# A change to a kernel

A Trainium2 kernel in raw Bass. Each change is traced through the code before it is run; then its result is given, and at the end why.

## The inputs

From the reference program:

~~~python
kernel_name = 'mk_lm_tower_d1_tok_ids512_r4_0ba816'
~~~

The reference program's inputs, by name, type and shape:

~~~text
x: int32 [8, 1024]
L0_tok_w: float32 [50257, 128]
L0_attn_Wq: float32 [128, 128]
L0_attn_Wk: float32 [128, 128]
L0_attn_Wv: float32 [128, 128]
L0_attn_Wo: float32 [128, 128]
L0_ffn_gate_w: float32 [64, 128]
L0_ffn_w1: float32 [64, 128, 64]
L0_ffn_w3: float32 [64, 128, 64]
L0_ffn_w2: float32 [64, 64, 128]
L0_ffn_sw1: float32 [128, 128]
L0_ffn_sw3: float32 [128, 128]
L0_ffn_sw2: float32 [128, 128]
~~~

## The kernel

This version passes the check below. Parts that the changes do not touch are left out, as marked.

~~~python
from contextlib import ExitStack
import concourse.bass as bass
from concourse import mybir
F32, BF16, I32, U32 = mybir.dt.float32, mybir.dt.bfloat16, mybir.dt.int32, mybir.dt.uint32
ALU = mybir.AluOpType
ACT = mybir.ActivationFunctionType
AX = mybir.AxisListType
P = 128
HEADS, HD = 8, 16
PAIRS = HEADS // 2
# ... lines 11 to 17 stand in the diff
GATHER, NORM1, PROJ, SCORE, VALUE, _, OUTP, NORM2, GATE, ROUTE, SCATTER = range(11)
def lm_tower(nc, x, tok_w, Wq, Wk, Wv, Wo, gate_w, w1, w3, w2, sw1, sw3, sw2, out):
    BATCH, SEQ = x.shape
    E, D, H = w1.shape
    TILES = BATCH * SEQ // P
    SEQ_TILES = SEQ // P
    LOOPS = TILES // DEPTH - HEAD_ROUNDS
    EPAIRS = E // 2
    SLOTS = E * CAP
    VW = 2 * HD + 1
# ... lines 28 to 32 left out
    with ctx:
        def sb(name, shape, dt=F32):
            return ctx.enter_context(nc.sbuf_tensor(name, shape, dt))
        def sem(name):
            return ctx.enter_context(nc.semaphore(name))
        ident = sb("ident", [P, P])
# ... lines 39 to 49 stand in the diff
        zeros = sb("zeros", [P, 1024])
        raw = sb("raw", [P, 4, P])
        wo_perm = sb("wo_perm", [P, P])
        raw_gate = sb("raw_gate", [E, P])
        WqT, WkT, WvT, WoT = (sb(n, [P, P]) for n in ("WqT", "WkT", "WvT", "WoT"))
        gateT = sb("gateT", [P, E])
        shared13 = sb("shared13", [P, 2, P])
        shared2 = sb("shared2", [P, P])
        ids_i = sb("ids_i", [TILES, P], I32)
        ids_f = sb("ids_f", [TILES, P])
        idsT = sb("idsT", [P, TILES])
# ... lines 61 to 66 stand in the diff
        st1, st2 = sb("st1", [P, 6]), sb("st2", [P, 6])
        mv = sb("mv", [P, 2, 2, 2])
# ... lines 69 to 94 stand in the diff
        w2s = sb("w2s", [P, DEPTH, P])
        xsT = sb("xsT", [P, 2, 4 * P])
        silu = sb("silu", [P, 2, 4, H])
# ... lines 98 to 105 left out
        silu3 = [xsT[:, 0, :], xsT[:, 1, :]]
        hT3 = [prob[:, 0, 0, :], prob[:, 0, 1, :]]
        acc = [prob[:, 1, 0, :], prob[:, 1, 1, :]]
# ... lines 109 to 116 stand in the diff
        p_q, p_k, p_log = ps[:, 6, 0:P], ps[:, 6, P:2 * P], ps[:, 6, 2 * P:2 * P + E]
        p_wo, p_rank = ps[:, 7, 0:P], ps[:, 7, P:P + E]
        p_o = ps[:, 7, 0:2 * PAIRS * VW]
        consts_ready = sem("consts_ready")
        pool_setup = sem("pool_setup")
        dve_setup = sem("dve_setup")
        weights_in = sem("weights_in")
        ids_in = sem("ids_in")
        shared_in = sem("shared_in")
        setup_T = sem("setup_T")
        zeroed = sem("zeroed")
# ... lines 128 to 148 stand in the diff
        xsT_done, xsT_ready = sem("xsT_done"), sem("xsT_ready")
        up_done, silu_ready, hid_ready = sem("up_done"), sem("silu_ready"), sem("hid_ready")
        hidT_done, hidT_ready = sem("hidT_done"), sem("hidT_ready")
        y_done, y_ready = sem("y_done"), sem("y_ready")
        y_out = [sem(f"y_out{r}") for r in range(DEPTH)]
        slots_now, slots_taken = sem("slots_now"), sem("slots_taken")
        y_got = [sem(f"y_got{r}") for r in range(2 * DEPTH)]
# ... lines 156 to 167 stand in the diff
        def live(t):
            return not isinstance(t, int) or 0 <= t < TILES
        def past(t, lag):
            return not isinstance(t, int) or t >= lag
# ... lines 172 to 181 left out
        def tile_cols(t, n=P):
            return bass.ds(t * n, n)
# ... lines 184 to 197 left out
        def _(sp):
# ... lines 199 to 203 left out
            rows = P * 1024 // D
# ... lines 205 to 262 left out
            for b in range(2):
                sp.wait_ge(stored[b], CREDIT + 16 * (TILES // (2 * DEPTH)))
            sp.wait_ge(zeroed, 16 * (N_ZERO + 1))
        @block.gpsimd
        def _(pool):
            done = [0]
            def link(ins):
                done[0] += 1
                ins.then_inc(pool_setup, 1)
                pool.wait_ge(pool_setup, done[0])
            pool.memset(zeros[:, :], 0.0).then_inc(consts_ready, 1)
            link(pool.memset(ident[:, :], 0.0))
            link(pool.affine_select(out=ident[:, :], in_=ident[:, :], compare_op=ALU.not_equal, fill=1.0, base=0,
                                    pattern=[[-1, P]], channel_multiplier=1))
            link(pool.memset(onesb[:, :], 1.0))
            link(pool.affine_select(out=before[:, :], in_=onesb[:, :], compare_op=ALU.is_ge, fill=0.0, base=-1,
                                    pattern=[[1, P]], channel_multiplier=-1))
            link(pool.memset(masks[:, :], 0.0))
            for half in range(2):
# ... lines 282 to 298 stand in the diff
                t, q, r = place(i, u, GATHER)
                if live(t):
                    pool.wait_ge(id_picked, t + 1)
                    if past(t, DEPTH):
                        pool.wait_ge(xn_ready, t - DEPTH + 1)
# ... lines 304 to 331 stand in the diff
                    pool.indirect_dma_start(out=hg[:, r, :], out_offset=None, in_=tok_w[:, :],
                                            in_offset=bass.IndirectOffsetOnAxis(ap=row_id[:, r:r + 1], axis=0)
                                            ).then_inc(gathered[r], 16)
                t, q, r = place(i, u, SCATTER)
# ... lines 336 to 344 left out
            with pool.Fori(0, TILES // (2 * DEPTH)) as g:
                for b in range(2):
                    pool.wait_ge(slots_now, 2 * g + b + 1)
                    pool.wait_ge(ysel_free, CREDIT + 2 * g + b)
                    pool.tensor_tensor(slot_now[:, b, :], slot_next[:, b, :], zero_i[:, :], ALU.add).then_inc(slots_taken, 1)
# ... lines 350 to 359 left out
        def _(pe):
            pe.wait_ge(pool_setup, N_POOL_SETUP)
            pe.wait_ge(weights_in, 16 * N_WEIGHTS)
            for n in range(3):
                pe.transpose(ps[:, 0, n * P:(n + 1) * P], raw[:, n, :], ident[:, :])
            pe.transpose(ps[:, 2, 0:E], raw_gate[:, :], ident[0:E, 0:E]).then_inc(setup_T, 1)
            pe.wait_ge(dve_setup, 2)
# ... lines 367 to 399 stand in the diff
                f, _, fr = place(i, u, OUTP)
                g, _, gr = place(i, u, GATE)
                h, _, hr = place(i, u, ROUTE)
                if live(c - 1):
                    pe.wait_ge(qk_ready, c)
# ... lines 405 to 411 stand in the diff
                    mm.then_inc(fold_done, 1)
                if live(c):
                    pe.wait_ge(xn_ready, c + 1)
                    pe.transpose(p_xT, xn[:, cr % 2, :], ident[:, :]).then_inc(xT_done, 1)
                if live(g):
# ... lines 417 to 433 stand in the diff
                    pe.wait_ge(mix_ready, f + 1)
                if live(c):
                    cur = xnT[:, W + (cr % 2) * P:W + (cr % 2) * P + P]
                    pe.matmul(p_q, WqT[:, :], cur, start=True, stop=True)
                    pe.matmul(p_k, WkT[:, :], cur, start=True, stop=True).then_inc(qk_done, 1)
# ... lines 439 to 483 stand in the diff
                    pe.wait_ge(xs_in[r], 16 * (q + 1))
                    if past(j, 2):
                        pe.wait_ge(xsT_ready, j - 1)
                    for s in range(4):
                        mm = pe.transpose(ps[:, r % 2, s * P:(s + 1) * P], xs[:, r, s * P:(s + 1) * P], ident[:, :])
                    mm.then_inc(xsT_done, 1)
                j, q, r = pair_place(i, u, 1)
                if pair_live(j):
# ... lines 492 to 495 left out
                    for s in range(4):
                        mm = pe.matmul(ps[:, 2 + r % 2, s * P:(s + 1) * P], xsT[:, r % 2, s * P:(s + 1) * P],
                                       w13[:, r, s // 2, :, :], start=True, stop=True)
                    mm.then_inc(up_done, 1)
                j, q, r = pair_place(i, u, 2)
                if pair_live(j):
# ... lines 502 to 504 left out
                    for n in range(2):
                        mm = pe.transpose(ps[:, 4, n * P:(n + 1) * P],
# ... lines 507 to 509 left out
                if pair_live(j):
# ... lines 511 to 513 left out
                    for n in range(2):
                        for e in range(2):
                            rows = slice(e * H, (e + 1) * H)
                            c = (r % 2) * 2 * P + n * P
                            mm = pe.matmul(ps[:, 5 + e, c:c + P], hidT[rows, r % 2, n * P:(n + 1) * P],
# ... lines 519 to 525 left out
            with pe.Fori(0, TILES // (2 * DEPTH)) as g:
                for b in range(2):
                    pe.wait_ge(hT3_ready, CREDIT + 2 * g + b)
                    cols = bass.ds((2 * g + b) * (DEPTH * P), DEPTH * P)
                    for n in range(2):
                        mm = pe.matmul(ps[:, n, :], shared13[:, n, :], x2T_all[:, cols], start=True, stop=True)
# ... lines 532 to 534 left out
                    for n in range(DEPTH):
                        mm = pe.matmul(ps[:, 2, n * P:(n + 1) * P], hT3[b][:, n * P:(n + 1) * P], shared2[:, :],
# ... lines 537 to 539 left out
        def _(dve):
            done = [0]
            def link(ins):
                done[0] += 1
                ins.then_inc(dve_setup, 1)
                dve.wait_ge(dve_setup, done[0])
            dve.wait_ge(weights_in, 16 * N_WEIGHTS)
            dve.wait_ge(ids_in, 16)
            link(dve.tensor_copy(wo_perm[:, :].rearrange("o (a b d) -> o a b d", a=2, b=PAIRS),
                                 raw[:, 3, :].rearrange("o (b a d) -> o a b d", a=2, b=PAIRS)))
            link(dve.tensor_copy(ids_f[:, :], ids_i[:, :]))
            dve.wait_ge(setup_T, 1)
            for n, wT in enumerate((WqT, WkT, WvT)):
                link(dve.tensor_copy(wT[:, :], ps[:, 0, n * P:(n + 1) * P]))
            link(dve.tensor_copy(gateT[:, :], ps[:, 2, 0:E]))
            dve.wait_ge(setup_T, 2)
# ... lines 556 to 653 stand in the diff
                    dve.wait_ge(rank_done, h + 1)
                if live(t):
                    dve.wait_ge(wo_done, t + 1)
                    dve.wait_ge(res_saved[r], 16 * (q + 1))
                    dve.tensor_tensor(hres[:, tile_cols(t)], p_wo, hres[:, tile_cols(t)], ALU.add).then_inc(res_ready, 1)
# ... lines 659 to 698 stand in the diff
                j, q, r = pair_place(i, u, 1)
                if pair_live(j):
                    b = r % 2
                    up = ps[:, 2 + b, :].rearrange("p (s a h) -> p s a h", s=4, a=2)
                    dve.wait_ge(silu_ready, j + 1)
                    if past(j, 2):
                        dve.wait_ge(hidT_done, j - 1)
                    dve.tensor_tensor(hid[:, b, :, :, :].rearrange("p n e h -> p e n h"),
                                      up[:, :, 1, :].rearrange("p (e n) h -> p e n h", e=2),
                                      silu[:, b, :, :].rearrange("p (e n) h -> p e n h", e=2),
                                      ALU.mult).then_inc(hid_ready, 1)
                j, q, r = pair_place(i, u, 3)
                if pair_live(j):
# ... lines 712 to 714 left out
                    dve.tensor_copy(ys[:, r, 0:2 * P], ps[:, 5, (r % 2) * 2 * P:(r % 2 + 1) * 2 * P]).then_inc(y_ready, 1)
# ... lines 716 to 722 left out
            with dve.Fori(0, TILES // (2 * DEPTH)) as g:
                for b in range(2):
# ... lines 725 to 729 left out
                    for n in range(DEPTH):
# ... lines 731 to 734 left out
                        dve.tensor_tensor(a, ps[:, 2, n * P:(n + 1) * P], hres[:, tile_cols(t)], ALU.add).then_inc(comb, 1)
                        dve.wait_ge(y_got[m], 32 * (g + 1))
                        for k in range(2):
                            dve.wait_ge(comb, CREDIT + c + k + 1)
                            ins = dve.scalar_tensor_tensor(a, ysel[:, m, k, :], gain_all[:, bass.ds(2 * t + k, 1)], a,
                                                           ALU.mult, ALU.add).then_inc(comb, 1)
                    dve.wait_ge(comb, CREDIT + COMB_STEPS * (gg + 1))
                    dve.wait_ge(slots_taken, gg + 1)
                    nxt = (gg + 2) & (TILES // DEPTH - 1)
                    dve.tensor_copy(slot_next[:, b, :], slot_all[:, bass.ds(nxt * (2 * DEPTH), 2 * DEPTH)]).then_inc(slots_now, 1)
                    dve.engine_nop().then_inc(ysel_free, 1)
# ... lines 746 to 771 stand in the diff
                    act.wait_ge(xT_done, c + 1)
                    if past(c, 1):
# ... lines 774 to 779 left out
                if live(g):
                    act.wait_ge(x2T_done, g + 1)
# ... lines 782 to 784 left out
                if live(c):
                    if cr % 2:
                        act.copy(xnT[:, 0:W], p_xT[:, W:P])
                    act.copy(xnT[:, W + (cr % 2) * P:W + (cr % 2 + 1) * P], p_xT).then_inc(xT_ready, 1)
                if live(f) or live(g):
# ... lines 790 to 821 stand in the diff
            def pair_step(i, u):
                j, q, r = pair_place(i, u, 0)
                if pair_live(j):
                    act.wait_ge(xsT_done, j + 1)
                    if past(j, 2):
                        act.wait_ge(up_done, j - 1)
                    act.copy(xsT[:, r % 2, :], ps[:, r % 2, :]).then_inc(xsT_ready, 1)
# ... lines 829 to 874 left out
~~~

## The check

Each version is built for the chip and then run in the instruction-level simulator with its race detector on. The run must end, and the outputs must be finite and agree with the reference within bounds. A version can fail by a data race, a semaphore race, a deadlock, NaN or inf, wrong values, a read of memory that it has not written, or a refusal by the build. The simulator fills memory that was never written with NaN and refuses most reads of bytes that still belong to an earlier tile. The race detector takes semaphore waits and drains, with what follows from them, as order. Queue order serves between TensorE's matmuls and transposes, except in the row-tile case below; on another engine it does not order a compute instruction's write after an earlier compute instruction's read, whatever the distance. It also counts as data races, when nothing orders them, two engines on one PSUM bank and 32-partition quadrant, reads included; two matmuls from different row tiles of one tiling mode into one bank and quadrant; and two Pool instructions in which different Q7 cores both read or both write the same 16 partitions, the cores being counted from each operand's start partition. A wait on an engine's compute instruction covers its earlier compute instructions. Most reads of SBUF or PSUM bytes last written under another tensor's name are refused, padding included.

## Change 1, to the kernel above

~~~diff
--- before.py
+++ after.py
@@ -11,7 +11,7 @@
 W = 64
 EPS = 1e-5
 SCALE = HD ** -0.5
-NEG = -1e30
+MASKED = 1e30
 CAP, ROUTE_SCALE = 256, 2.5
 DEPTH = 4
 HEAD_ROUNDS, TAIL_ROUNDS = 3, 3
@@ -39,11 +39,12 @@
         identb = sb("identb", [P, P], BF16)
         fold2 = sb("fold2", [P, W])
         before = sb("before", [P, P], BF16)
+        base = sb("base", [P, E], BF16)
         count = sb("count", [P, E], BF16)
         onesb = sb("onesb", [P, P], BF16)
         masks = sb("masks", [P, 3 * P], BF16)
-        rowmask = sb("rowmask", [P, 2])
-        expert_no = sb("expert_no", [P, E])
+        qscale = sb("qscale", [P, 2])
+        limit_of = sb("limit_of", [P, E])
         expert_noi = sb("expert_noi", [P, E], I32)
         neghalf = sb("neghalf", [P, 2])
         epscol = sb("epscol", [P, 2])
@@ -61,6 +62,9 @@
         hres = sb("hres", [P, TILES * P])
         x2T_all = sb("x2T_all", [P, TILES * P])
         slot_all = sb("slot_all", [P, 2 * TILES], I32)
+        top_all = sb("top_all", [P, 2 * TILES])
+        best_all = sb("best_all", [P, 2 * TILES])
+        sum_all, inv_all = sb("sum_all", [P, TILES]), sb("inv_all", [P, TILES])
         gain_all = sb("gain_all", [P, 2 * TILES])
         row_id = sb("row_id", [P, DEPTH], I32)
         hg = sb("hg", [P, DEPTH, P])
@@ -69,26 +73,24 @@
         rs = sb("rs", [P, 2, 2, 2])
         xn = sb("xn", [P, 2, P])
         xnT = sb("xnT", [P, W + 2 * P])
-        KT = sb("KT", [P, W + 2 * P])
+        KT = sb("KT", [P, W + DEPTH * P])
         QT = sb("QT", [P, 2, 2, 2, W])
         V = sb("V", [P, DEPTH, 2, PAIRS * VW])
-        mx, nmx = sb("mx", [P, 2, PAIRS, 2]), sb("nmx", [P, 2, PAIRS, 2])
-        prob = sb("prob", [P, 2, 2, PAIRS * P])
-        probT = sb("probT", [P, 2, PAIRS * P])
+        low = sb("low", [P, 2, PAIRS, 2])
+        prob = sb("prob", [P, 2, 2, 2 * 2 * P])
+        probT = sb("probT", [P, 2, 2 * 2 * P])
         rsum = sb("rsum", [P, 2, 2 * PAIRS])
         attn = sb("attn", [P, 2, 2, P])
         mixT = sb("mixT", [P, 2, 2, P])
         x2 = sb("x2", [P, DEPTH, P])
         elog = sb("elog", [P, 2, E])
         negd = sb("negd", [P, E])
-        negs = sb("negs", [P, 2])
         top = sb("top", [P, 8])
         topi = sb("topi", [P, 8], U32)
-        idx = sb("idx", [P, 2, 2])
+        limit = sb("limit", [P, 2])
         pick = sb("pick", [P, 2, 2, E], BF16)
-        tsum, trec = sb("tsum", [P, 1]), sb("trec", [P, 1])
         rank = sb("rank", [P, 2, E])
-        pos, over, slotf = sb("pos", [P, 2]), sb("over", [P, 2]), sb("slotf", [P, 2])
+        seat, over = sb("seat", [P, 2]), sb("over", [P, 2])
         slot = sb("slot", [P, DEPTH, 2], I32)
         xs = sb("xs", [P, DEPTH, 4 * P])
         w13 = sb("w13", [P, DEPTH, 2, 2, H])
@@ -109,8 +111,8 @@
         ps = ctx.enter_context(nc.psum_tensor("ps", [P, 8, 512], F32))
         def S(pair):
             return ps[:, pair, 0:2 * P]
-        def PT(blk):
-            return ps[:, 4 + blk, :]
+        def PT(half):
+            return ps[:, 4 + half, :]
         p_v = ps[:, 4, 0:2 * P]
         p_xT, p_mix = ps[:, 6, 0:P], ps[:, 6, P:3 * P]
         p_fold, p_x2T = ps[:, 6, P:2 * P], ps[:, 6, 2 * P:3 * P]
@@ -128,21 +130,24 @@
         id_picked = sem("id_picked")
         gathered = [sem(f"gathered{r}") for r in range(DEPTH)]
         res_saved = [sem(f"res_saved{r}") for r in range(DEPTH)]
-        ln1, rstd, xn_ready = sem("ln1"), sem("rstd"), sem("xn_ready")
+        stats1, stats2, aggr1, aggr2 = sem("stats1"), sem("stats2"), sem("aggr1"), sem("aggr2")
+        var_ready, rstd, xn_ready = sem("var_ready"), sem("rstd"), sem("xn_ready")
         xT_done, xT_ready = sem("xT_done"), sem("xT_ready")
         qk_done, qk_ready = sem("qk_done"), sem("qk_ready")
         v_done, v_ready = sem("v_done"), sem("v_ready")
-        s_done, max_done, max_ready = sem("s_done"), sem("max_done"), sem("max_ready")
-        p_ready, pT_done, pT_ready = sem("p_ready"), sem("pT_done"), sem("pT_ready")
+        s_done, low_ready, p_ready, pT_done, pT_ready = (
+            [sem(f"{name}{half}") for half in range(2)] for name in ("s_done", "low_ready", "p_ready", "pT_done", "pT_ready"))
         o_done, rsum_ready, attn_ready = sem("o_done"), sem("rsum_ready"), sem("attn_ready")
         fold_done, mix_ready = sem("fold_done"), sem("mix_ready")
         wo_done, res_ready = sem("wo_done"), sem("res_ready")
-        ln2, x2_ready = sem("ln2"), sem("x2_ready")
-        x2T_done, counted = sem("x2T_done"), sem("counted")
+        x2_ready = sem("x2_ready")
+        x2T_done, counted_first, counted = sem("x2T_done"), sem("counted_first"), sem("counted")
         x2T_saved = [sem(f"x2T_saved{b}") for b in range(2)]
         log_done, elog_ready = sem("log_done"), sem("elog_ready")
-        picking = sem("picking")
-        rank_done, rank_read, ranking = sem("rank_done"), sem("rank_read"), sem("ranking")
+        negd_ready, top_ready, top_saved = sem("negd_ready"), sem("top_ready"), sem("top_saved")
+        topi_ready, limit_ready, pick_ready = sem("topi_ready"), sem("limit_ready"), sem("pick_ready")
+        rank_done, rank_read, seat_ready = sem("rank_done"), sem("rank_read"), sem("seat_ready")
+        over_ready, slot_ready, slots_saved, gains = sem("over_ready"), sem("slot_ready"), sem("slots_saved"), sem("gains")
         scattered = [sem(f"scattered{r}") for r in range(DEPTH)]
         xs_in = [sem(f"xs_in{r}") for r in range(DEPTH)]
         w_in = [sem(f"w_in{r}") for r in range(DEPTH)]
@@ -156,12 +161,9 @@
         sh_done, silu3_ready, hT3_ready = sem("sh_done"), sem("silu3_ready"), sem("hT3_ready")
         sh2_done, comb, ysel_free = sem("sh2_done"), sem("comb"), sem("ysel_free")
         stored = [sem(f"stored{b}") for b in range(2)]
-        LN_STEPS, RSTD_STEPS = 2, 2
-        PICK_STEPS, PICKED = 9, 6
-        RANK_STEPS = 5
         COMB_STEPS = 3 * DEPTH
         CREDIT = 1
-        N_POOL_SETUP, N_DVE_SETUP, N_WEIGHTS, N_ZERO = 14, 15, 5, SLOTS * D // (P * 1024)
+        N_POOL_SETUP, N_DVE_SETUP, N_WEIGHTS, N_ZERO = 15, 17, 5, SLOTS * D // (P * 1024)
         def place(i, u, k):
             s = DEPTH * HEAD_ROUNDS + u - k
             return DEPTH * i + s, i + s // DEPTH, s % DEPTH
@@ -282,17 +284,18 @@
                 rows = slice(half * W, half * W + W)
                 for c in (P, 2 * P):
                     pool.affine_select(out=masks[rows, c:c + W], in_=masks[rows, c:c + W], compare_op=ALU.is_ge,
-                                       fill=NEG, base=-1, pattern=[[1, W]], channel_multiplier=-1)
+                                       fill=MASKED, base=-1, pattern=[[1, W]], channel_multiplier=-1)
                 for c in (W, P + W, 2 * P + W):
                     mask_ins = pool.affine_select(out=masks[rows, c:c + W], in_=masks[rows, c:c + W], compare_op=ALU.is_ge,
-                                                  fill=NEG, base=0, pattern=[[-1, W]], channel_multiplier=1)
+                                                  fill=MASKED, base=0, pattern=[[-1, W]], channel_multiplier=1)
                 link(mask_ins)
-            link(pool.memset(masks[:, 0:W], NEG))
+            link(pool.memset(masks[:, 0:W], MASKED))
             link(pool.iota(expert_noi[:, :], pattern=[[1, E]], base=0, channel_multiplier=0))
             link(pool.memset(neghalf[:, :], -0.5))
             link(pool.memset(epscol[:, :], EPS))
             link(pool.memset(zero_i[:, :], 0))
             link(pool.memset(count[:, :], 0.0))
+            link(pool.memset(base[:, :], 0.0))
             link(pool.memset(xnT[:, :], 0.0))
             assert done[0] == N_POOL_SETUP
             def step(i, u):
@@ -304,28 +307,27 @@
                         pool.wait_ge(res_saved[r], 16 * q)
                 t, q, r = place(i, u, SCATTER)
                 if live(t):
-                    pool.wait_ge(ranking, RANK_STEPS * (t + 1))
+                    pool.wait_ge(slot_ready, t + 1)
                     if isinstance(t, int) and t == 0:
                         pool.wait_ge(zeroed, 16 * (N_ZERO + 1))
                 a, _, ar = place(i, u, NORM1)
                 b, _, _ = place(i, u, NORM2)
-                n = RSTD_STEPS * a
                 if live(a) or live(b):
                     lo, hi = (0 if live(a) else 1), (2 if live(b) else 1)
                     if live(a):
-                        pool.wait_ge(ln1, LN_STEPS * (a + 1))
+                        pool.wait_ge(aggr1, a + 1)
                     if live(b):
-                        pool.wait_ge(ln2, LN_STEPS * (b + 1))
+                        pool.wait_ge(aggr2, b + 1)
                     pool.tensor_tensor(rs[:, ar % 2, 0, lo:hi], mv[:, ar % 2, lo:hi, 1], epscol[:, lo:hi],
-                                       ALU.add).then_inc(rstd, 1)
-                    pool.wait_ge(rstd, n + 1)
+                                       ALU.add).then_inc(var_ready, 1)
+                    pool.wait_ge(var_ready, a + 1)
                     pool.tensor_tensor(rs[:, ar % 2, 1, lo:hi], rs[:, ar % 2, 0, lo:hi], neghalf[:, lo:hi],
                                        ALU.pow).then_inc(rstd, 1)
                 t, q, r = place(i, u, SCATTER)
                 if live(t):
                     pool.wait_ge(rank_done, t + 1)
-                    pool.tensor_tensor(count[:, :], count[:, :], pick[:, r % 2, 0, :], ALU.add).then_inc(counted, 1)
-                    pool.wait_ge(counted, 2 * t + 1)
+                    pool.tensor_tensor(count[:, :], count[:, :], pick[:, r % 2, 0, :], ALU.add).then_inc(counted_first, 1)
+                    pool.wait_ge(counted_first, t + 1)
                     pool.tensor_tensor(count[:, :], count[:, :], pick[:, r % 2, 1, :], ALU.add).then_inc(counted, 1)
                 t, q, r = place(i, u, GATHER)
                 if live(t):
@@ -367,33 +369,33 @@
             pe.transpose(ps[:, 1, 0:P], wo_perm[:, :], ident[:, :])
             pe.transpose(ps[:, 3, 0:TILES], ids_f[:, :], ident[0:TILES, 0:TILES]).then_inc(setup_T, 1)
             pe.wait_ge(dve_setup, N_DVE_SETUP)
-            def score(i, u, pairs):
+            def score(i, u, half):
                 t, q, r = place(i, u, SCORE)
                 if not live(t):
                     return
                 pe.wait_ge(qk_ready, t + 1)
-                if past(t, 1):
-                    pe.wait_ge(p_ready, PAIRS * (t - 1) + pairs[-1] + 1)
                 c = P
                 if r == 0:
                     start = (t % SEQ_TILES == 0) if isinstance(t, int) else (i & 1)
                     c = P - start * P
+                pairs = (2 * half, 2 * half + 1)
                 for pair in pairs:
                     pe.matmul(S(pair), identb[:, :], masks[:, bass.ds(c, 2 * P)], start=True, stop=False)
                 for blk in range(2):
                     for pair in pairs:
                         rows = slice(32 * pair, 32 * pair + 32)
-                        c0 = (r % 2) * P + blk * W
+                        c0 = r * P + blk * W
                         mm = pe.matmul(S(pair)[:, blk * P:(blk + 1) * P],
                                        QT[rows, r % 2, blk, :, :].rearrange("p a q -> p (a q)"), KT[rows, c0:c0 + P],
                                        start=False, stop=(blk == 1))
-                        if blk == 1:
-                            mm.then_inc(s_done, 1)
-            def turn_probs(t, r, blk):
-                for pair in range(PAIRS):
-                    mm = pe.transpose(PT(blk)[:, pair * P:(pair + 1) * P],
-                                      prob[:, r % 2, blk, pair * P:(pair + 1) * P], ident[:, :])
-                mm.then_inc(pT_done, 1)
+                mm.then_inc(s_done[half], 1)
+            def turn_probs(t, r, half):
+                pe.wait_ge(p_ready[half], t + 1)
+                if past(t, 1):
+                    pe.wait_ge(pT_ready[half], t)
+                for n in range(4):
+                    mm = pe.transpose(PT(half)[:, n * P:(n + 1) * P], prob[:, r % 2, half, n * P:(n + 1) * P], ident[:, :])
+                mm.then_inc(pT_done[half], 1)
             def step(i, u):
                 c, _, cr = place(i, u, PROJ)
                 e, _, er = place(i, u, VALUE)
@@ -405,7 +407,7 @@
                 if live(g - 1):
                     pe.wait_ge(elog_ready, g)
                 if live(f):
-                    pe.wait_ge(attn_ready, 2 * (f + 1))
+                    pe.wait_ge(attn_ready, f + 1)
                     for blk in range(2):
                         mm = pe.matmul(p_fold[:, blk * W:(blk + 1) * W], attn[:, fr % 2, blk, :], fold2[:, :],
                                        start=True, stop=True)
@@ -417,17 +419,10 @@
                     pe.wait_ge(x2_ready, g + 1)
                     pe.transpose(p_x2T, x2[:, gr, :], ident[:, :]).then_inc(x2T_done, 1)
                 if live(e):
-                    pe.wait_ge(p_ready, PAIRS * (e + 1))
-                    if past(e, 1):
-                        pe.wait_ge(pT_ready, 2 * e - 1)
                     if live(c - 1):
                         pe.wait_ge(v_ready, c)
                     turn_probs(e, er, 0)
-                score(i, u, (0, 1))
-                if live(e):
-                    if past(e, 1):
-                        pe.wait_ge(pT_ready, 2 * e)
-                    turn_probs(e, er, 1)
+                score(i, u, 0)
                 if live(c):
                     pe.wait_ge(xT_ready, c + 1)
                 if live(f) or live(g):
@@ -439,45 +434,50 @@
                 if live(g):
                     pe.matmul(p_log, mixT[:, gr % 2, 1, :], gateT[:, :], start=True, stop=True).then_inc(log_done, 1)
                 if live(e - 1):
-                    pe.wait_ge(attn_ready, 2 * e)
-                if live(f - 1):
-                    pe.wait_ge(res_ready, f)
-                if live(h - 1):
-                    pe.wait_ge(rank_read, h)
+                    pe.wait_ge(attn_ready, e)
+                else:
+                    if live(f - 1):
+                        pe.wait_ge(res_ready, f)
+                    if live(h - 1):
+                        pe.wait_ge(rank_read, h)
                 if live(f):
                     pe.matmul(p_wo, mixT[:, fr % 2, 0, :], WoT[:, :], start=True, stop=True).then_inc(wo_done, 1)
                 if live(h):
-                    pe.wait_ge(picking, PICK_STEPS * h + PICKED)
+                    pe.wait_ge(pick_ready, h + 1)
                     if past(h, 1):
-                        pe.wait_ge(counted, 2 * h)
-                    pe.matmul(p_rank, onesb[:, :], count[:, :], start=True, stop=False)
+                        pe.wait_ge(counted, h)
+                    pe.matmul(p_rank, onesb[:, :], base[:, :], start=True, stop=False)
+                    pe.matmul(p_rank, onesb[:, :], count[:, :], start=False, stop=False)
                     pe.matmul(p_rank, before[:, :], pick[:, hr % 2, 0, :], start=False, stop=False)
                     pe.matmul(p_rank, before[:, :], pick[:, hr % 2, 1, :], start=False, stop=True).then_inc(rank_done, 1)
+                if live(e):
+                    turn_probs(e, er, 1)
                 if live(c):
                     if live(e):
-                        pe.wait_ge(pT_ready, 2 * e + 1)
-                    if past(c, 1):
-                        pe.wait_ge(v_ready, c)
+                        pe.wait_ge(pT_ready[0], e + 1)
                     for blk in range(2):
                         c0 = (cr % 2) * P + blk * W
                         mm = pe.matmul(p_v[:, blk * P:(blk + 1) * P], xnT[:, c0:c0 + P], WvT[:, :], start=True, stop=True)
                     mm.then_inc(v_done, 1)
-                score(i, u, (2, 3))
                 if live(e):
                     if live(f):
                         pe.wait_ge(res_ready, f + 1)
                     if live(h):
                         pe.wait_ge(rank_read, h + 1)
                     pe.wait_ge(v_ready, e + 1)
-                    for blk in range(2):
-                        pe.wait_ge(pT_ready, 2 * e + blk + 1)
-                        for pair in range(PAIRS):
-                            o0 = (blk * PAIRS + pair) * VW
-                            mm = pe.matmul(p_o[:, o0:o0 + VW], probT[:, blk, pair * P:(pair + 1) * P],
-                                           V[:, er, blk, pair * VW:(pair + 1) * VW], start=True, stop=True)
-                        mm.then_inc(o_done, 1)
+                    for half in range(2):
+                        pe.wait_ge(pT_ready[half], e + 1)
+                        for n in range(2):
+                            for blk in range(2):
+                                pair = 2 * half + n
+                                o0 = (blk * PAIRS + pair) * VW
+                                k0 = (2 * n + blk) * P
+                                mm = pe.matmul(p_o[:, o0:o0 + VW], probT[:, half, k0:k0 + P],
+                                               V[:, er, blk, pair * VW:(pair + 1) * VW], start=True, stop=True)
+                    mm.then_inc(o_done, 1)
+                score(i, u, 1)
             rounds(pe, step)
-            pe.wait_ge(attn_ready, 2 * TILES)
+            pe.wait_ge(attn_ready, TILES)
             def pair_step(i, u):
                 j, q, r = pair_place(i, u, 0)
                 if pair_live(j):
@@ -556,98 +556,86 @@
             dve.tensor_copy(idsT[:, :], ps[:, 3, 0:TILES])
             link(dve.tensor_copy(WoT[:, :], ps[:, 1, 0:P]))
             dve.wait_ge(pool_setup, N_POOL_SETUP)
-            dve.tensor_copy(expert_no[:, :], expert_noi[:, :])
+            link(dve.tensor_scalar(limit_of[:, :], expert_noi[:, :], float(CAP), float(CAP), ALU.mult, ALU.add))
+            link(dve.tensor_scalar(base[0:1, :], limit_of[0:1, :], float(CAP), None, ALU.subtract))
             link(dve.tensor_copy(identb[:, :], ident[:, :]))
             link(dve.tensor_tensor(fold2[:, :], ident[:, 0:W], ident[:, W:2 * W], ALU.add))
             view = ident[:, :].rearrange("p (g c) -> p g c", c=2 * HD)
             for a in range(2):
-                link(dve.tensor_reduce(rowmask[:, a:a + 1], view[:, :, a * HD:(a + 1) * HD], AX.XY, ALU.add))
+                link(dve.tensor_reduce(qscale[:, a:a + 1], view[:, :, a * HD:(a + 1) * HD], AX.XY, ALU.add))
+            link(dve.tensor_scalar(qscale[:, :], qscale[:, :], -SCALE, None, ALU.mult))
             link(dve.memset(attn[:, :, :, :], 0.0))
             link(dve.memset(V[:, :, :, :], 1.0))
             link(dve.memset(KT[:, :], 0.0))
-            link(dve.memset(idx[:, :, :], 0.0))
             assert done[0] == N_DVE_SETUP
-            def row_max(i, u, pair):
-                t, q, r = place(i, u, SCORE)
-                if live(t):
-                    n = PAIRS * t + pair
-                    dve.wait_ge(s_done, n + 1)
-                    dve.tensor_reduce(mx[:, r % 2, pair, :], S(pair).rearrange("p (b k) -> p b k", b=2), AX.X,
-                                      ALU.max).then_inc(max_done, 1)
-                    dve.wait_ge(max_done, n + 1)
-                    if past(t, 2):
-                        dve.wait_ge(p_ready, n - 2 * PAIRS + 1)
-                    dve.tensor_scalar(nmx[:, r % 2, pair, :], mx[:, r % 2, pair, :], -SCALE, None,
-                                      ALU.mult).then_inc(max_ready, 1)
+            def row_low(t, r, half):
+                if live(t):
+                    dve.wait_ge(s_done[half], t + 1)
+                    scores = ps[:, 2 * half:2 * half + 2, 0:2 * P].rearrange("p n (b k) -> p n b k", b=2)
+                    dve.tensor_reduce(low[:, r % 2, 2 * half:2 * half + 2, :], scores, AX.X, ALU.min
+                                      ).then_inc(low_ready[half], 1)
             def step(i, u):
                 gt, gq, gr = place(i, u, GATHER)
                 at, aq, ar = place(i, u, NORM1)
                 bt, bq, br = place(i, u, NORM2)
+                et, _, er = place(i, u, VALUE)
                 t, q, r = place(i, u, ROUTE)
-                n, b = PICK_STEPS * t, r % 2
+                b = r % 2
                 ab = ar % 2
-                if live(at):
-                    dve.wait_ge(gathered[ar], 16 * (aq + 1))
-                if live(bt):
-                    dve.wait_ge(res_ready, bt + 1)
-                if live(t):
-                    dve.wait_ge(elog_ready, t + 1)
-                    dve.tensor_scalar(negd[:, :], elog[:, b, :], -1.0, -1.0, ALU.mult, ALU.add).then_inc(picking, 1)
-                if live(at):
-                    dve.bn_stats(st1[:, :], hg[:, ar, :]).then_inc(ln1, 1)
-                if live(bt):
-                    dve.bn_stats(st2[:, :], hres[:, tile_cols(bt)]).then_inc(ln2, 1)
-                    dve.wait_ge(ln2, LN_STEPS * bt + 1)
-                if live(at):
-                    dve.wait_ge(ln1, LN_STEPS * at + 1)
-                if live(t):
-                    dve.wait_ge(picking, n + 1)
                 if live(gt):
                     if past(gt, DEPTH):
                         dve.wait_ge(gathered[gr], 16 * gq)
                     dve.tensor_copy(row_id[:, gr:gr + 1], idsT[:, bass.ds(gt, 1)]).then_inc(id_picked, 1)
                 if live(at):
-                    dve.bn_aggr(mv[:, ab, 0, :], st1[:, :]).then_inc(ln1, 1)
+                    dve.wait_ge(gathered[ar], 16 * (aq + 1))
                 if live(bt):
-                    dve.bn_aggr(mv[:, ab, 1, :], st2[:, :]).then_inc(ln2, 1)
-                if live(t):
-                    dve.max(top[:, :], negd[:, :]).then_inc(picking, 1)
-                    dve.wait_ge(picking, n + 2)
-                    dve.reciprocal(negs[:, :], top[:, 0:2]).then_inc(picking, 1)
-                    dve.max_index(topi[:, :], top[:, :], negd[:, :]).then_inc(picking, 1)
-                    dve.wait_ge(picking, n + 4)
-                    dve.tensor_copy(idx[:, b, :], topi[:, 0:2]).then_inc(picking, 1)
-                    dve.wait_ge(picking, n + 5)
+                    dve.wait_ge(res_ready, bt + 1)
+                if live(t):
+                    dve.wait_ge(elog_ready, t + 1)
+                    dve.tensor_scalar(negd[:, :], elog[:, b, :], -1.0, -1.0, ALU.mult, ALU.add).then_inc(negd_ready, 1)
+                if live(at):
+                    dve.bn_stats(st1[:, :], hg[:, ar, :]).then_inc(stats1, 1)
+                if live(bt):
+                    dve.bn_stats(st2[:, :], hres[:, tile_cols(bt)]).then_inc(stats2, 1)
+                    dve.wait_ge(stats2, bt + 1)
+                if live(at):
+                    dve.wait_ge(stats1, at + 1)
+                if live(t):
+                    dve.wait_ge(negd_ready, t + 1)
+                row_low(et, er, 1)
+                if live(at):
+                    dve.bn_aggr(mv[:, ab, 0, :], st1[:, :]).then_inc(aggr1, 1)
+                if live(bt):
+                    dve.bn_aggr(mv[:, ab, 1, :], st2[:, :]).then_inc(aggr2, 1)
+                if live(t):
+                    dve.max(top[:, :], negd[:, :]).then_inc(top_ready, 1)
+                    dve.wait_ge(top_ready, t + 1)
+                    dve.tensor_copy(top_all[:, tile_cols(t, 2)], top[:, 0:2]).then_inc(top_saved, 1)
+                    dve.max_index(topi[:, :], top[:, :], negd[:, :]).then_inc(topi_ready, 1)
+                    dve.wait_ge(topi_ready, t + 1)
+                    dve.tensor_scalar(limit[:, :], topi[:, 0:2], float(CAP), float(CAP), ALU.mult, ALU.add).then_inc(limit_ready, 1)
+                    dve.wait_ge(limit_ready, t + 1)
                     if past(t, 2):
-                        dve.wait_ge(counted, 2 * (t - 1))
-                    dve.tensor_tensor(pick[:, b, :, :], expert_no[:, :].unsqueeze(1).to_broadcast([P, 2, E]),
-                                      idx[:, b, :].unsqueeze(2).to_broadcast([P, 2, E]), ALU.is_equal).then_inc(picking, 1)
-                row_max(i, u, 0)
-                row_max(i, u, 1)
+                        dve.wait_ge(counted, t - 1)
+                    dve.tensor_tensor(pick[:, b, :, :], limit_of[:, :].unsqueeze(1).to_broadcast([P, 2, E]),
+                                      limit[:, :].unsqueeze(2).to_broadcast([P, 2, E]), ALU.is_equal).then_inc(pick_ready, 1)
+                st, _, sr = place(i, u, SCORE)
+                row_low(st, sr, 0)
                 t, q, r = place(i, u, NORM1)
                 if live(t):
-                    dve.wait_ge(rstd, RSTD_STEPS * (t + 1))
+                    dve.wait_ge(rstd, t + 1)
                     if past(t, 2):
                         dve.wait_ge(xT_done, t - 1)
                     dve.tensor_scalar(xn[:, r % 2, :], hg[:, r, :], mv[:, r % 2, 0, 0:1], rs[:, r % 2, 1, 0:1], ALU.subtract,
                                       ALU.mult).then_inc(xn_ready, 1)
                 t, q, r = place(i, u, NORM2)
                 if live(t):
-                    dve.wait_ge(rstd, RSTD_STEPS * (t + NORM2 - NORM1 + 1))
+                    dve.wait_ge(rstd, t + NORM2 - NORM1 + 1)
                     if past(t, DEPTH):
                         dve.wait_ge(x2T_done, t - DEPTH + 1)
                         dve.wait_ge(scattered[r], 32 * q)
                     dve.tensor_scalar(x2[:, r, :], hres[:, tile_cols(t)], mv[:, r % 2, 1, 0:1], rs[:, r % 2, 1, 1:2], ALU.subtract,
                                       ALU.mult).then_inc(x2_ready, 1)
-                t, q, r = place(i, u, ROUTE)
-                if live(t):
-                    n = PICK_STEPS * t
-                    dve.tensor_scalar(tsum[:, :], negs[:, 0:1], negs[:, 1:2], -1e-20, ALU.add, ALU.add).then_inc(picking, 1)
-                    dve.wait_ge(picking, n + 7)
-                    dve.reciprocal(trec[:, :], tsum[:, :]).then_inc(picking, 1)
-                    dve.wait_ge(picking, n + 8)
-                    dve.tensor_scalar(gain_all[:, tile_cols(t, 2)], negs[:, :], trec[:, 0:1], ROUTE_SCALE, ALU.mult,
-                                      ALU.mult).then_inc(picking, 1)
                 h, _, hr = place(i, u, ROUTE)
                 t, q, r = place(i, u, OUTP)
                 if live(h):
@@ -659,40 +647,53 @@
                 if live(h):
                     dve.tensor_tensor(rank[:, :, :], p_rank.unsqueeze(1).to_broadcast([P, 2, E]), pick[:, hr % 2, :, :],
                                       ALU.mult).then_inc(rank_read, 1)
-                row_max(i, u, 2)
-                row_max(i, u, 3)
+                    dve.wait_ge(rank_read, h + 1)
+                    dve.tensor_reduce(seat[:, :], rank[:, :, :], AX.X, ALU.add).then_inc(seat_ready, 1)
+                    dve.wait_ge(seat_ready, h + 1)
+                    dve.tensor_tensor(over[:, :], seat[:, :], limit[:, :], ALU.is_ge).then_inc(over_ready, 1)
+                    dve.wait_ge(over_ready, h + 1)
+                    dve.scalar_tensor_tensor(slot[:, hr, :], over[:, :], float(2 * SLOTS), seat[:, :], ALU.mult,
+                                             ALU.add).then_inc(slot_ready, 1)
                 t, q, r = place(i, u, VALUE)
                 if live(t):
-                    dve.wait_ge(o_done, 2 * (t + 1))
+                    dve.wait_ge(o_done, t + 1)
                     o = p_o.rearrange("p (b g c) -> p b g c", b=2, c=VW)
                     rr = rsum[:, r % 2, :].rearrange("p (b g) -> p b g", b=2)
                     dve.reciprocal(rr, o[:, :, :, 2 * HD]).then_inc(rsum_ready, 1)
+                    if live(h) and hr == DEPTH - 1:
+                        dve.wait_ge(slot_ready, h + 1)
+                        dve.tensor_scalar(slot_all[:, bass.ds((h - hr) * 2, 2 * DEPTH)],
+                                          slot[:, :, :].rearrange("p t k -> p (t k)"), float(SLOTS), None, ALU.min
+                                          ).then_inc(slots_saved, 1)
                     dve.wait_ge(rsum_ready, t + 1)
                     if past(t, 2):
                         dve.wait_ge(fold_done, t - 1)
                     for a in range(2):
                         rows = slice(a * W, (a + 1) * W)
-                        dve.tensor_tensor(
+                        ins = dve.tensor_tensor(
                             attn[rows, r % 2, :, a * W:(a + 1) * W].rearrange("p b (g d) -> p b g d", d=HD),
                             o[rows, :, :, a * HD:(a + 1) * HD],
-                            rr[rows].unsqueeze(3).to_broadcast([W, 2, PAIRS, HD]), ALU.mult).then_inc(attn_ready, 1)
-                t, q, r = place(i, u, ROUTE)
-                if live(t):
-                    n = RANK_STEPS * t
-                    b = r % 2
-                    dve.wait_ge(rank_read, t + 1)
-                    dve.tensor_reduce(pos[:, :], rank[:, :, :], AX.X, ALU.add).then_inc(ranking, 1)
-                    dve.wait_ge(ranking, n + 1)
-                    dve.tensor_scalar(over[:, :], pos[:, :], float(CAP), float(2 * SLOTS), ALU.is_ge, ALU.mult)
-                    dve.scalar_tensor_tensor(slotf[:, :], idx[:, b, :], float(CAP), pos[:, :], ALU.mult,
-                                             ALU.add).then_inc(ranking, 1)
-                    dve.wait_ge(ranking, n + 2)
-                    dve.tensor_tensor(slotf[:, :], slotf[:, :], over[:, :], ALU.add).then_inc(ranking, 1)
-                    dve.wait_ge(ranking, n + 3)
-                    dve.tensor_scalar(slot_all[:, tile_cols(t, 2)], slotf[:, :], float(SLOTS), None,
-                                      ALU.min).then_inc(ranking, 1)
-                    dve.tensor_copy(slot[:, r, :], slotf[:, :]).then_inc(ranking, 1)
+                            rr[rows].unsqueeze(3).to_broadcast([W, 2, PAIRS, HD]), ALU.mult)
+                    ins.then_inc(attn_ready, 1)
+                elif live(h) and hr == DEPTH - 1:
+                    dve.wait_ge(slot_ready, h + 1)
+                    dve.tensor_scalar(slot_all[:, bass.ds((h - hr) * 2, 2 * DEPTH)],
+                                      slot[:, :, :].rearrange("p t k -> p (t k)"), float(SLOTS), None, ALU.min
+                                      ).then_inc(slots_saved, 1)
             rounds(dve, step)
+            dve.wait_ge(top_saved, TILES)
+            dve.reciprocal(best_all[:, :], top_all[:, :]).then_inc(gains, 1)
+            dve.wait_ge(gains, 1)
+            best = best_all[:, :].rearrange("p (t k) -> p t k", k=2)
+            dve.scalar_tensor_tensor(sum_all[:, :], best[:, :, 0], -1e-20, best[:, :, 1], ALU.add, ALU.add).then_inc(gains, 1)
+            dve.wait_ge(gains, 2)
+            dve.reciprocal(inv_all[:, :], sum_all[:, :]).then_inc(gains, 1)
+            dve.wait_ge(gains, 3)
+            dve.scalar_tensor_tensor(gain_all[:, :].rearrange("p (t k) -> p t k", k=2), best, ROUTE_SCALE,
+                                     inv_all[:, :].unsqueeze(2).to_broadcast([P, TILES, 2]), ALU.mult, ALU.mult
+                                     ).then_inc(gains, 1)
+            dve.wait_ge(gains, 4)
+            dve.wait_ge(slots_saved, TILES // DEPTH)
             for s in y_out:
                 dve.engine_nop().then_inc(s, CREDIT)
             def pair_step(i, u):
@@ -746,26 +747,27 @@
         @block.scalar
         def _(act):
             act.wait_ge(dve_setup, N_DVE_SETUP)
-            def exps(i, u, pair):
-                t, q, r = place(i, u, SCORE)
-                if live(t):
-                    act.wait_ge(max_ready, PAIRS * t + pair + 1)
-                    if past(t, 2) and pair == 0:
-                        act.wait_ge(pT_done, 2 * (t - 1))
-                    for blk in range(2):
-                        ins = act.activation(prob[:, r % 2, blk, pair * P:(pair + 1) * P],
-                                             S(pair)[:, blk * P:(blk + 1) * P], ACT.Exp,
-                                             bias=nmx[:, r % 2, pair, blk:blk + 1], scale=SCALE)
-                    ins.then_inc(p_ready, 1)
-            def copy_pT(i, u, blk):
+            def exps(t, r, half):
+                if live(t):
+                    act.wait_ge(low_ready[half], t + 1)
+                    for n in range(2):
+                        pair = 2 * half + n
+                        for blk in range(2):
+                            k0 = (2 * n + blk) * P
+                            ins = act.activation(prob[:, r % 2, half, k0:k0 + P], S(pair)[:, blk * P:(blk + 1) * P], ACT.Exp,
+                                                 bias=low[:, r % 2, pair, blk:blk + 1], scale=-1.0)
+                    ins.then_inc(p_ready[half], 1)
+            def copy_pT(i, u, half):
                 t, q, r = place(i, u, VALUE)
                 if live(t):
-                    act.wait_ge(pT_done, 2 * t + blk + 1)
+                    act.wait_ge(pT_done[half], t + 1)
                     if past(t, 1):
-                        act.wait_ge(o_done, 2 * t + blk - 1)
-                    act.copy(probT[:, blk, :], PT(blk)).then_inc(pT_ready, 1)
+                        act.wait_ge(o_done, t)
+                    act.copy(probT[:, half, :], PT(half)).then_inc(pT_ready[half], 1)
             def step(i, u):
                 c, _, cr = place(i, u, PROJ)
+                d, _, dr = place(i, u, SCORE)
+                e, _, er = place(i, u, VALUE)
                 f, _, fr = place(i, u, OUTP)
                 g, gq, gr = place(i, u, GATE)
                 if live(c):
@@ -790,32 +792,30 @@
                     lo, hi = (0 if live(f) else 1), (2 if live(g) else 1)
                     act.copy(mixT[:, fr % 2, lo:hi, :], p_mix.rearrange("p (n c) -> p n c", n=2)[:, lo:hi, :]
                              ).then_inc(mix_ready, 1)
+                exps(e, er, 1)
                 copy_pT(i, u, 0)
-                exps(i, u, 0)
-                exps(i, u, 1)
+                exps(d, dr, 0)
                 copy_pT(i, u, 1)
                 if live(g):
                     act.wait_ge(log_done, g + 1)
                     if past(g, 2):
-                        act.wait_ge(picking, PICK_STEPS * (g - 1))
+                        act.wait_ge(negd_ready, g - 1)
                 if live(c):
                     act.wait_ge(qk_done, c + 1)
-                    if past(c, 1):
-                        act.wait_ge(s_done, PAIRS * c)
+                    if past(c, 2):
+                        act.wait_ge(s_done[1], c - 1)
                     for a in range(2):
                         act.activation(QT[:, cr % 2, :, a, :], p_q.rearrange("p (b q) -> p b q", b=2), ACT.Identity,
-                                       scale=rowmask[:, a:a + 1])
-                    if cr % 2:
+                                       scale=qscale[:, a:a + 1])
+                    if cr == DEPTH - 1:
                         act.copy(KT[:, 0:W], p_k[:, W:P])
-                    act.copy(KT[:, W + (cr % 2) * P:W + (cr % 2 + 1) * P], p_k).then_inc(qk_ready, 1)
+                    act.copy(KT[:, W + cr * P:W + (cr + 1) * P], p_k).then_inc(qk_ready, 1)
                 if live(g):
                     act.activation(elog[:, gr % 2, :], p_log, ACT.Exp, scale=-1.0).then_inc(elog_ready, 1)
-                exps(i, u, 2)
-                exps(i, u, 3)
                 if live(c):
                     act.wait_ge(v_done, c + 1)
                     if past(c, DEPTH):
-                        act.wait_ge(o_done, 2 * (c - DEPTH + 1))
+                        act.wait_ge(o_done, c - DEPTH + 1)
                     act.copy(V[:, cr, :, :].rearrange("p b (g c) -> p b g c", c=VW)[:, :, :, 0:2 * HD],
                              p_v.rearrange("p (b g c) -> p b g c", b=2, c=2 * HD)).then_inc(v_ready, 1)
             rounds(act, step)
~~~

### Trace

1. Hunks in order.
- Names: `NEG` becomes `MASKED` (+1e30); `base`, `qscale`, `limit_of`, `limit`, `seat`, `low`, `top_all`, `best_all`, `sum_all`, `inv_all` arrive.
- `KT` grows from 2 to 4 tile slots; `prob`/`probT` are indexed by half (same bytes); `PT(half)` is bank 4 or 5.
- Semaphores: step counters split into single ones; five become per-half pairs. `N_POOL_SETUP` 15, `N_DVE_SETUP` 17.
- Pool: mask fill, `base` memset, waits on `aggr1`, `aggr2`, `var_ready`, `counted_first`.
- PE: `score` and `turn_probs` per half, banks 0-5; new p_rank term and order of waits in bank 7; one `o_done` per tile.
- DVE: `row_low`, routing chain, batched `slot_all`, gains after the rounds.
- ACT: `exps` per half, `KT` ring, `QT` scaled by `qscale`.

2. Setup counts. DVE links: wo_perm 1, ids_f 2, three weights 5, gateT 6, WoT 7, limit_of 8, base 9, identb 10, fold2 11, qscale 12 and 13, its scaling 14, attn 15, V 16, KT 17. That is 17. Pool adds one link, 15. `base` is zeroed by Pool, and DVE writes row 0 after `pool_setup`; PE reads it after `dve_setup` 17.

3. Signs. `qscale` holds -SCALE or -0, so a score is -SCALE·q·k, and masked entries are +1e30. `low` is the minimum, which is -max. `scale=-1.0` with bias `low` gives exp(s - max); masked entries give exp(-1e30) = 0. Every row has its own key unmasked, so the sum is at least 1. No NaN source here.

4. Do the score banks lose order with the `p_ready` wait removed from `score`? At a step SCORE is t and VALUE is e = t-1. `score(i,u,0)` follows `turn_probs(e, er, 0)`, which waits `p_ready[0] >= e+1 = t`: exps of t-1 on banks 0,1 are done. `score(i,u,1)` follows `turn_probs(e, er, 1)` in the same way for banks 2,3. Only t=0 has no e, and its banks were last read in setup, before `dve_setup` 17. `s_done[half]` rides on the last matmul; the Trainium skill's TensorE page says matmuls complete in program order even when row tiles overlap, so pair 2·half is covered too.

5. `low` and `prob` reuse. DVE writes `low` for t after `s_done[half] >= t+1`, itself behind `p_ready[half] >= t`: readers of t-2 finished. ACT overwrites `prob[r%2, half]`: for half 0, `copy_pT(e,0)` just waited `pT_done[0] >= d`, covering d-1; for half 1, the last step's copy waited `pT_done[1] >= e`, covering e-1. The old explicit wait is replaced. `probT` is held by `o_done >= t`, all matmuls of t-1.

6. Bank 4 is shared by PT(0) and p_v. PE writes p_v after `pT_ready[0] >= e+1`. The removed `v_ready >= c` matters at c=1, e=-1: what shows that ACT has read tile 0's p_v? PE waits `xT_ready >= 2`; that copy for tile 1 is queued on ACT after tile 0's V copy, and a wait covers earlier instructions. Closed, and the next `turn_probs(e,0)` waits `v_ready >= c`. Bank 5 is held by `pT_ready[1] >= t`.

7. Bank 7. p_wo for f follows `attn_ready >= e`; DVE's attn of e-1 comes after that step's `res_ready` and `rank_read`, so all three readers are covered, and the `else` serves the tail. DVE reads p_wo only after `rank_done >= h+1`, so PE is not writing p_rank then. p_o waits `res_ready >= f+1` and `rank_read >= h+1`.

8. `KT`/`QT`. For c=3 ACT waits `s_done[1] >= 2`, so tiles 0 and 1 are scored; it overwrites `KT[:,0:64]`, read last by tile 0. For c=4 slot 0 was read by tiles 0 and 1, and the wait is 3 (tiles 0-2). r=1 reads columns 128 to 320, that is the second half of tile 0 and all of tile 1. `QT[c%2]` was read by c-2, covered. Tile 0 sees the zeroed left window.

9. Routing values. onesb·base adds 256e (row 0 only), exact in bf16 for such small e. seat = 256e + position; limit = 256e + 256; `over` is seat >= limit; slot = over·2·SLOTS + seat. This equals the old formula. `pick` compares equal integers. `slot_all` clips to SLOTS from the int32 slot, exact below 2^24. Gains: top = -1-exp(-x), reciprocal is -sigmoid, sum with -1e-20, inverse, times 2.5: as before.

10. DVE hazards. Each read after write in the chain has a wait: negd_ready, top_ready, topi_ready, limit_ready, rank_done, rank_read, seat_ready, over_ready, slot_ready. Writes after reads: top is overwritten after `topi_ready`, which covers the queued `top_all` copy. `limit` is overwritten after `over_ready`. `seat` and `over` of h are overwritten after the next step's `negd_ready` or `rank_read` wait, which covers the slot instruction. `slot[:,0]` at h=4 comes after the `slot_all` read at h=3, and the same self-waits cover it. Scatter of tile h-4 finished by the `scattered` wait at NORM2 of tile h. At a=2, `bn_aggr` overwrites mv[0] after `stats1 >= 3`, which covers the xn read at a=0.

11. Pool counts. `var_ready` and `rstd` rise once per step from a=0 on, while a or b is live; a+1 holds into the tail, and NORM2 waits t+7 = a+1. `counted` rises once per tile: PE waits h, pick reuse waits t-1, covering t-2. `elog` reuse waits `negd_ready >= g-1`, covering g-2.

12. Is there a cycle? PE's `turn_probs(e,0)` needs last step's exps. ACT's `exps(e,1)` needs `low_ready[1]`, from scores issued last step. `exps(d,0)` needs score 0, which PE issues before it waits on ACT's xT. PE's `turn_probs(e,1)` needs `pick_ready`, which DVE makes before `row_low(st,0)`, and `counted >= h`, from Pool after aggr1/aggr2. p_v needs copy_pT 0; o_done precedes `score 1`. No cycle. In the tail `slots_saved` fires in either branch, once per hr=3, totalling TILES//DEPTH.

13. Legality and space. Pool touches only SBUF; DVE's two-bank PSUM read is a plain 4-D pattern, one PSUM input. The operands of the new two-input instructions start at one partition. KT adds 1 KiB and the gain buffers 6·TILES words; no total is formed.

14. Weighing. No fault was met. The riskiest new access is PE's rewrite of score banks 0-3 without its own wait; `pe.wait_ge(p_ready[half], t + 1)` in `turn_probs` closes it. The forecast is a pass, with residual doubt over unprinted lines.

Verdict before the run: it passes the check (chance of passing: 87 in 100).

### Result

The version passed the check.

## Why change 1 passed

A near version failed with a data race:

~~~text
PsumBankConflict: PSUM bank conflict (core 0): PE WRITE(ps) and the earlier DVE READ(ps) both use PSUM bank 7, partitions 0-31, and nothing orders them: the earlier instruction is DVE instruction #1454 and engine PE is only synchronized with DVE instructions through #1452.
Prior Instruction I-3229 : DVE TensorTensor out=[dt.float32@rank_set:[[128, 128], [1, 128]]] in=[dt.float32@ps_set+3712:[[4096, 128], [0, 2], [1, 64]], dt.bfloat16@pick_set+128:[[256, 128], [1, 128]]] op=AluOpType.mult  update:S[rank_read]++1
[cut]
~~~

From that version to this one:

~~~diff
--- before.py
+++ after.py
@@ -436,4 +436,9 @@
                 if live(e - 1):
                     pe.wait_ge(attn_ready, e)
+                else:
+                    if live(f - 1):
+                        pe.wait_ge(res_ready, f)
+                    if live(h - 1):
+                        pe.wait_ge(rank_read, h)
                 if live(f):
                     pe.matmul(p_wo, mixT[:, fr % 2, 0, :], WoT[:, :], start=True, stop=True).then_inc(wo_done, 1)
@@ -442,6 +447,4 @@
                     if past(h, 1):
                         pe.wait_ge(counted, h)
-                        if not live(e - 1):
-                            pe.wait_ge(rank_read, h)
                     pe.matmul(p_rank, onesb[:, :], base[:, :], start=True, stop=False)
                     pe.matmul(p_rank, onesb[:, :], count[:, :], start=False, stop=False)
~~~

The place most likely to break is PSUM bank 7, shared by `p_wo`, `p_rank` and `p_o`. While VALUE tiles run, `pe.wait_ge(attn_ready, e)` is enough: DVE issues the attention product after that step's `res_ready` and `rank_read` instructions, and a wait covers an engine's earlier instructions.

In the tail that cover stops. At e = TILES+1, tile e-1 = TILES is not live, but f = TILES-1 still is and h = TILES-4. The `else` branch then waits `res_ready >= f` and `rank_read >= h` before `p_wo` is written. Before the change both waits stood under their own `live(f - 1)` and `live(h - 1)` tests, whether or not tile e-1 was live.

The near version had no `else`. Its `rank_read` wait stood after the `p_wo` matmul, just before `p_rank`. Its message names DVE's read at `ps_set+3712` = 7·512+128, the `p_rank` columns, updating `rank_read`; `pick_set+128` is an odd tile, which fits h-1 = TILES-5. The PE writer is not named; likely it is `p_wo` of the last tile.

The deciding rule, two engines on one bank and quadrant needing order, comes from the check, the message and the Trainium skill's PSUM page, which lists such a collision as a hardware error.

The trace in hindsight. The forecast was right. Step 7 decided it: it found that attention follows "that step's `res_ready` and `rank_read`" and that "the `else` serves the tail". It did not run that tail with numbers; e = TILES+1, f = TILES-1, h = TILES-4 confirm it. Step 14 named the score banks as riskiest, while the near version's run points to bank 7. The pass settles step 13's unformed space total for the build, and the doubt in step 14 over unprinted lines for this check.

To carry over. When one wait replaces several because its producer is queued later, run the pipeline's last steps, where that producer has stopped, and check that each other reader of the same PSUM bank is still waited for before the first write.
